# A change to a kernel

A Trainium2 kernel in raw Bass. Each change is traced through the code before it is run; then its result is given, and at the end why.

## The inputs

The reference program's inputs, by name, type and shape:

~~~text
x: float32 [4, 96, 56, 56]
L0_conv_w_qkv: float32 [144, 96]
L0_conv_w_proj: float32 [96, 48]
L0_conv_b_proj: float32 [96]
L1_conv_w_in: float32 [384, 96]
L1_conv_conv_w: float32 [192, 1, 3, 3]
L1_conv_conv_b: float32 [192]
L1_conv_x_proj_weight: float32 [8, 38, 192]
L1_conv_dt_projs_weight: float32 [8, 192, 6]
L1_conv_dt_projs_bias: float32 [8, 192]
L1_conv_A_logs: float32 [1536, 16]
L1_conv_Ds: float32 [1536]
L1_conv_ln_w: float32 [192]
L1_conv_ln_b: float32 [192]
L1_conv_w_out: float32 [96, 192]
L2_conv_w1: float32 [192, 96]
L2_conv_b1: float32 [192]
L2_conv_w2: float32 [96, 192]
L2_conv_b2: float32 [96]
L2_conv_ln_w: float32 [96]
L2_conv_ln_b: float32 [96]
L3_conv_in_proj_w: float32 [384, 96]
L3_conv_conv_w: float32 [192, 1, 3, 3]
L3_conv_conv_b: float32 [192]
L3_conv_x_proj_w: float32 [4, 38, 192]
L3_conv_dt_proj_w: float32 [4, 192, 6]
L3_conv_dt_proj_b: float32 [4, 192]
L3_conv_A_log: float32 [4, 192, 16]
L3_conv_Ds: float32 [4, 192]
L3_conv_ln_g: float32 [192]
L3_conv_ln_b: float32 [192]
L3_conv_c1_w: float32 [384, 192, 1, 1]
L3_conv_c1_b: float32 [384]
L3_conv_bn1_g: float32 [384]
L3_conv_bn1_b: float32 [384]
L3_conv_bn1_m: float32 [384]
L3_conv_bn1_v: float32 [384]
L3_conv_c2_w: float32 [384, 1, 3, 3]
L3_conv_c2_b: float32 [384]
L3_conv_bn2_g: float32 [384]
L3_conv_bn2_b: float32 [384]
L3_conv_bn2_m: float32 [384]
L3_conv_bn2_v: float32 [384]
L3_conv_c3_w: float32 [96, 384, 1, 1]
L3_conv_c3_b: float32 [96]
L3_conv_se1_w: float32 [48, 96]
L3_conv_se1_b: float32 [48]
L3_conv_se2_w: float32 [96, 48]
L3_conv_se2_b: float32 [96]
~~~

## The kernel

This version passes the check below. Parts that the changes do not touch are left out, as marked.

~~~python
from contextlib import ExitStack
import numpy as np
import concourse.bass as bass
from concourse import mybir
F32 = mybir.dt.float32
BF16 = mybir.dt.bfloat16
ALU = mybir.AluOpType
ACT = mybir.ActivationFunctionType
AX = mybir.AxisListType
H = W = 56
L = H * W
T = 448
NT = L // T
C = 96
NI = 4
class Chip:
    def __init__(self, nc, ctx, D):
        self.nc, self.D, self.names = nc, D, 0
        self.PS = ctx.enter_context(nc.psum_tensor("PS", [128, 8, 512], F32))
    def sb(self, ctx, name, shape, dt=F32):
        self.names += 1
        return ctx.enter_context(self.nc.sbuf_tensor(f"{name}_{self.names}", shape, dt))
    def sem(self, ctx, name):
        self.names += 1
        return ctx.enter_context(self.nc.semaphore(f"{name}_{self.names}"))
# ... lines 26 to 32 left out
class Sems:
    def __init__(self, chip, ctx):
        self.chip, self.ctx, self.held = chip, ctx, []
    def __call__(self, name):
        s = self.chip.sem(self.ctx, name)
        self.held.append(s)
        return s
    def zero(self):
        nums = sorted(s.num for s in self.held)
        runs = []
        for n in nums:
            if runs and runs[-1][1] == n:
                runs[-1][1] = n + 1
            else:
                runs.append([n, n + 1])
        for a, b in runs:
            self.chip.nc.all_engine_barrier(sems_to_clear=range(a, b))
def view(t, off, dims, parts=None):
    base = t[:] if not isinstance(t, bass.AP) else t
    p = list(base.ap[0])
    if parts is not None:
        p[1] = parts
# ... lines 55 to 88 stand in the diff
                            ("mean96", [C, C], F32), ("sel", [C, 16, 128], BF16), ("identb", [128, 128], BF16), ("nidentb", [128, 128], BF16),
                            ("nident", [128, 128], F32),
                            ("ones", [128, 128], F32), ("eps5", [128, 1], F32), ("one", [128, 1], F32),
                            ("mone", [128, 1], F32), ("lneps", [128, 1], F32)):
        K[name] = chip.sb(ctx, name, shape, dt)
    with ExitStack() as c2:
        sems = Sems(chip, c2)
        ld = sems("const_ld")
        wide = chip.sb(c2, "selw", [C, 16, 128])
        def sp(e):
            for name in ("ident", "gn", "blk", "mean96"):
                e.dma_start(K[name][:], D[name]).then_inc(ld, 16)
            e.dma_start(wide[:], D["sel"]).then_inc(ld, 16)
            e.wait_ge(ld, 80)
        def dve(e):
            e.memset(K["ones"][:], 1.0)
            e.memset(K["eps5"][:], 1e-5)
            e.memset(K["one"][:], 1.0)
            e.memset(K["mone"][:], -1.0)
            e.memset(K["lneps"][:], 13.815510557964274)
            e.wait_ge(ld, 80)
            e.tensor_copy(K["identb"][:], K["ident"][:])
            e.tensor_scalar(K["nident"][:], K["ident"][:], -1.0, None, ALU.mult)
            e.tensor_scalar(K["nidentb"][:], K["ident"][:], -1.0, None, ALU.mult)
            e.tensor_copy(K["sel"][:], wide[:])
# ... lines 114 to 119 left out
NG, NS = 3 * NI, 13 * NT
# ... lines 121 to 124 left out
def max_units(at):
    return range(at * 175 // NS, (at + 1) * 175 // NS)
def prep_items(at):
    return [f for f in range(PREP) if 3 * f // 2 + 1 == at]
def finish_item(at):
    if 35 <= at < 35 + 2 * NT:
        return ("scale" if (at - 35) % 2 == 0 else "add"), (at - 35) // 2
    return {9: ("out", 0), 22: ("recip", 0)}.get(at, (None, 0))
def bank7_uses():
# ... lines 134 to 147 left out
    last = None
    for g in range(NG):
        b, h = divmod(g, 3)
        for at in range(NS):
            if last is not None:
                use("comb", *last)
                last = None
            m = g * NS + at - 3
            if m >= 0 and m % 13 == 12:
                last = divmod(m // 13, NT)
            what, qc = finish_item(at)
            if g and what == "add":
                use("add", g - 1, qc)
            if h == 1 and b + 1 < NI:
                for f in prep_items(at):
# ... lines 163 to 170 left out
def attention(chip, K, D, src, dst, scr):
    PS = chip.PS
    scale = float(C) ** -0.5
    B7 = bank7_uses()
    with ExitStack() as ctx:
        sb = lambda n, s, d=F32: chip.sb(ctx, n, s, d)
# ... lines 177 to 179 left out
        xres, xg = sb("xres", [C, 2, L]), sb("xg", [C, L])
# ... lines 181 to 193 left out
        small = sb("small", [128, 8])
        s_, m_, v_, r_ = (small[0:C, i:i + 1] for i in range(4))
        pm = PS[0:C, 7, 0:1]
        sems = Sems(chip, ctx)
        w_ld, xg_ld = sems("w_ld"), sems("xg_ld")
        x_ld = [sems("x_ld") for _ in range(2)]
        ones, v_one = sems("ones"), sems("v_one")
        b7_full, b7_free = sems("b7_full"), sems("b7_free")
        gn_dve, gn_act = sems("gn_dve"), sems("gn_act")
# ... lines 203 to 211 left out
        def pe(e):
            def norm(b, f):
                k = B7["norm", b, f]
                if f == 1:
                    e.wait_ge(gn_dve, 4 * b + 1)
                    e.wait_ge(b7_free, k)
                    e.matmul(pm, K["gn"][:], s_, start=True, stop=True).then_inc(b7_full, 1)
                else:
                    e.wait_ge(gn_act, b + 1)
                    e.wait_ge(b7_free, k)
                    e.matmul(pm, K["gn"][:], v_, start=True, stop=True).then_inc(b7_full, 1)
            def qk(b, t):
                e.wait_ge(gn_dve, 4 * b + 4)
                e.wait_ge(b7_free, B7["qk", b, t])
                e.matmul(PS[0:C, 7, 0:T], wqk[:], xg[:, t * T:t * T + T], start=True, stop=True).then_inc(b7_full, 1)
            def values(b, t):
                k0, kn = KT[t]
                e.wait_ge(b7_free, B7["v", b, t])
                e.matmul(PS[0:kn, 7, 0:48], xg[:, k0:k0 + kn], wv[:], start=True, stop=True).then_inc(b7_full, 1)
# ... lines 231 to 247 left out
            def rows(g, i):
# ... lines 249 to 251 left out
                tiles = range(4 * i, min(4 * i + 4, 25))
# ... lines 253 to 257 left out
            def pv(m):
                g, at = divmod(m, NS)
# ... lines 260 to 286 left out
            last = None
            for g in range(NG):
# ... lines 289 to 293 left out
                for at in range(NS):
# ... lines 295 to 306 left out
                    if last is not None:
                        combine(*last)
                        last = None
# ... lines 310 to 313 left out
                    elif m >= 0 and m % 13 == 12:
                        pv(m)
                        last = divmod(m // 13, NT)
# ... lines 317 to 332 left out
        def act(e):
# ... lines 334 to 383 left out
            last = None
            for g in range(NG):
                b, h = divmod(g, 3)
                for at in range(NS):
# ... lines 388 to 393 left out
                    e.activation(Pr[0:kn, n % NPR, 0:nt, :], PS[0:kn, 2 * (n % 2):2 * (n % 2) + nt, 0:T], ACT.Exp,
                                 scale=scale).then_inc(s_exp, 1)
                    if last is not None:
                        combine(*last)
                        last = None
                    if n >= 3 and (n - 3) % 13 == 12:
                        out(n - 3)
                        last = divmod((n - 3) // 13, NT)
# ... lines 402 to 409 left out
        def dve(e):
            def prep(b, f):
                x = xg[:]
                if f == 0:
                    e.wait_ge(xg_ld, 16 * (b + 1))
                    e.reduce_sum(s_, x, axis=AX.X).then_inc(gn_dve, 1)
                elif f == 1:
                    e.wait_ge(b7_full, B7["norm", b, 1] + 1)
                    e.tensor_copy(m_, pm).then_inc(b7_free, 1)
                elif f == 2:
                    e.wait_ge(b7_free, B7["norm", b, 1] + 1)
                    e.tensor_scalar(x, x, m_, None, ALU.subtract).then_inc(gn_dve, 1)
                elif f == 5:
                    e.wait_ge(b7_free, B7["norm", b, 4] + 1)
                    e.reciprocal(s_, r_).then_inc(gn_dve, 1)
                elif f == 6:
                    e.wait_ge(gn_dve, 4 * b + 3)
                    e.tensor_scalar(x, x, s_, None, ALU.mult).then_inc(gn_dve, 1)
                elif 8 <= f < 8 + 2 * NT:
                    t = (f - 8) // 2
                    cols = slice(t * T, t * T + T)
                    if f % 2 == 0:
                        e.wait_ge(qk_hi, NT * b + t + 1)
                        e.tensor_tensor(rem[:, t % 2, :], PS[0:C, 7, 0:T], parts[0][:, cols],
                                        ALU.subtract).then_inc(b7_free, 1)
                    else:
                        e.wait_ge(qk_mid, NT * b + t + 1)
                        e.tensor_tensor(parts[2][:, cols], rem[:, t % 2, :], parts[1][:, cols],
                                        ALU.subtract).then_inc(qk_low, 1)
            def maximum(g, u):
# ... lines 440 to 442 left out
                e.tensor_reduce(mx[0:qn, t, i:i + 1], PS[0:qn, 5 + n % 2, 0:T], AX.X, ALU.max).then_inc(mx_red, 1)
            def negative(g):
                steps = 5 * g
                e.wait_ge(mx_red, 175 * (g + 1))
                e.tensor_reduce(mr[:], mx[:], AX.X, ALU.max).then_inc(summed, 1)
                e.wait_ge(summed, steps + 1)
                e.tensor_scalar(mr[:], mr[:], -1.0, None, ALU.mult).then_inc(summed, 1)
# ... lines 450 to 454 left out
                e.tensor_tensor(mr2[:], mr[:], nm[:, :, 0], ALU.subtract).then_inc(summed, 1)
# ... lines 456 to 458 left out
                e.tensor_tensor(nm[:, :, 2], mr2[:], nm[:, :, 1], ALU.subtract).then_inc(neg, 1)
            def finish(g, what, qc):
                b, h = divmod(g, 3)
                cols = slice(qc * T, qc * T + T)
                if what == "recip":
                    e.wait_ge(den_in, 16 * (g + 1))
                    e.reciprocal(dn[:], dn[:]).then_inc(recip, 1)
                elif what == "scale":
                    e.wait_ge(recip_in, 16 * (g + 1))
                    if g or qc >= 2:
                        back = divmod(g * NT + qc - 2, NT)
                        e.wait_ge(b7_full, B7["add", back[0], back[1]] + 1)
                    e.tensor_tensor(oh[:, qc % 2, :], ost[0:16, g % 2, cols], rb[:, cols], ALU.mult).then_inc(scaled, 1)
                elif what == "add":
                    x = xres[:, b % 2, cols]
                    e.wait_ge(b7_full, B7["add", g, qc] + 1)
                    if h == 0:
                        e.wait_ge(x_ld[b % 2], 16 * (b // 2 + 1))
                        e.scalar_tensor_tensor(out=x, in0=PS[0:C, 7, 0:T], scalar=bp[:], in1=x, op0=ALU.add,
                                               op1=ALU.add).then_inc(b7_free, 1)
                    else:
                        e.wait_ge(b7_free, B7["add", g - 1, qc] + 1)
                        e.tensor_tensor(x, PS[0:C, 7, 0:T], x, ALU.add).then_inc(b7_free, 1)
# ... lines 482 to 492 left out
            for g in range(NG):
                b, h = divmod(g, 3)
                for at in range(NS):
# ... lines 496 to 499 left out
                    if g:
                        finish(g - 1, what, qc)
                    for u in units:
                        maximum(g + 1, u)
                    if h == 1 and b + 1 < NI:
                        for f in prep_items(at):
# ... lines 506 to 508 left out
            finish(NG - 1, "recip", 0)
            for qc in range(NT):
                finish(NG - 1, "scale", qc)
                finish(NG - 1, "add", qc)
        def pool(e):
            e.memset(V[:], 1.0).then_inc(v_one, 1)
        def sp(e):
            def load_g(b):
                if b:
                    e.wait_ge(b7_full, B7["v", b - 1, 24] + 1)
                e.dma_start(xg[:], src[b]).then_inc(xg_ld, 16)
            def load(b):
                if b >= 2:
                    e.wait_ge(x_out[b % 2], 16 * NT * (b // 2))
                e.dma_start(xres[:, b % 2, :], src[b]).then_inc(x_ld[b % 2], 16)
            def stack(g):
# ... lines 525 to 530 left out
                for j, (a, c) in enumerate([(0, 0), (0, 1), (1, 0), (1, 1), (0, 2), (2, 0)]):
# ... lines 532 to 534 left out
            def finish(g, what, qc):
                b, h = divmod(g, 3)
                d0, d1 = scr[2 * (g % 2)], scr[2 * (g % 2) + 1]
                if what == "out":
                    e.wait_ge(b7_free, B7["comb", g, NT - 1] + 1)
                    e.dma_start(d0, ost[16:17, g % 2, :]).then_inc(den_out, 16)
                    e.wait_ge(den_out, 16 * (g + 1))
                    if g:
                        e.wait_ge(recip_out, 16 * g)
                    e.dma_start(dn[:], d0.rearrange("a (p f) -> (a p) f", p=112)).then_inc(den_in, 16)
                elif what == "recip":
                    e.wait_ge(recip, g + 1)
                    e.dma_start(d1.rearrange("a (p f) -> (a p) f", p=112), dn[:]).then_inc(recip_out, 16)
                    e.wait_ge(recip_out, 16 * (g + 1))
                    if g:
                        e.wait_ge(scaled, NT * g)
                    e.dma_start(rb[:], d1.broadcast_to([16, L])).then_inc(recip_in, 16)
                elif what == "add" and h == 2:
                    cols = slice(qc * T, qc * T + T)
                    e.wait_ge(b7_free, B7["add", g, qc] + 1)
                    e.dma_start(dst[b][:, cols], xres[:, b % 2, cols]).then_inc(x_out[b % 2], 16)
            for t, k in ((wqk, "wqk"), (wv, "wv"), (wp, "wp"), (bp, "bp"), (comb, "comb")):
                e.dma_start(t[:], D[k]).then_inc(w_ld, 16)
# ... lines 558 to 561 left out
            for g in range(NG):
# ... lines 563 to 569 left out
                for at in range(NS):
                    what, qc = finish_item(at)
                    if g:
                        finish(g - 1, what, qc)
# ... lines 574 to 576 left out
            finish(NG - 1, "out", 0)
            finish(NG - 1, "recip", 0)
            for qc in range(NT):
                finish(NG - 1, "add", qc)
            for b in range(2):
                e.wait_ge(x_out[b], 16 * NT * 2)
                e.wait_ge(x_ld[b], 32)
        chip.stage(pe, act, dve, pool, sp)
        sems.zero()
def pieces(order, j, w):
    j8 = 8 * j
    if order == 0:
        return [(j8 * w, [[w, 8], [1, 56]], 0, [[56, 8], [1, 56]])]
    if order == 1:
        return [(j8, [[1, 8], [w, 56]], 0, [[56, 8], [1, 56]])]
    step, n1 = (w + 1, 56 - j8) if order == 2 else (w - 1, j8 + 1)
    wrap = -56 if order == 2 else 56
    out = [(j8, [[1, 8], [step, n1]], 0, [[56, 8], [1, n1]])]
    if n1 < 56:
        out.append((j8 + wrap + n1 * step, [[1, 8], [step, 56 - n1]], n1, [[56, 8], [1, 56 - n1]]))
    return out
def run_dims(off, dims, rev):
    return (T - 1 - off, [[-s, n] for s, n in dims]) if rev else (off, dims)
def mirrored(off, dims, ro, rd):
    back = lambda o, ds: o + sum((k - 1) * s for s, k in ds)
    return back(off, dims), [[-s, k] for s, k in dims], T - 1 - back(ro, rd), rd
class Layer:
    def __init__(self, pre, ratio, scans, width, dup):
# ... lines 605 to 619 stand in the diff
        dy, dx = k // 3, k % 3
        x = pad[:, c, 8 * t + dy:8 * t + dy + 8, dx:dx + 56]
        if k == 0:
            e.tensor_scalar(o, x, cw[:, c, 0:1], None, ALU.mult).then_inc(done, 1)
        else:
# ... lines 625 to 688 stand in the diff
                    if t:
# ... lines 690 to 737 stand in the diff
                    e.dma_start(zd[pair, :, c - 3, t * T:t * T + T], zst[:, c - 3, :]).then_inc(z_out[c - 3], 16)
            for c in range(3):
# ... lines 740 to 745 stand in the diff
    NK, ratio = len(lay.scans), lay.ratio
    ON_DVE = 1 if ratio else 2
    NBS = 5 if ratio else 6
    HB, YB, XB = (3, 4, 7) if ratio else (2, 4, 7)
    NA, NW = (4, 3) if ratio else (2, 0)
    NQS = NK * NT
    NG = 16 * NQS
    NU = 3 * NG
    n = H * w
    X = PS[:, XB, 0:T]
    def use(q, what, c=0):
        return 7 * q + {"proj": 0, "delta": 1, "total": 4}[what] + c
    def tile(q):
        k, j = divmod(q, NT)
        order, rev = lay.scans[k]
        return k, j, order, rev, (NT - 1 - j if rev else j)
    with ExitStack() as ctx:
        sb = lambda n, s, d=F32: chip.sb(ctx, n, s, d)
# ... lines 764 to 784 left out
        sems = Sems(chip, ctx)
# ... lines 786 to 802 left out
        def pe(e):
# ... lines 804 to 813 left out
            def pre_delta(q, c):
                e.wait_ge(x_free, use(q, "delta", c))
                e.matmul(X, dw[:, q // NT % 2, c, :], dts[:], start=True, stop=True).then_inc(x_full, 1)
            def total(q, c):
# ... lines 818 to 822 left out
                e.matmul(X, K["ident"][:], du[:, s, c, :], start=True, stop=False)
                e.matmul(X, K["nident" if ratio else "ident"][:], w1[:, c, :], start=False, stop=False)
                e.wait_ge(logd, 3 * q + c + 1)
                e.matmul(X, K["ident"][:], logs(q)[:, c, :], start=False, stop=False)
                e.matmul(X, K["ident"][:], dl[:, s, c, :], start=False, stop=True).then_inc(x_full, 1)
# ... lines 828 to 839 left out
            def gather_n(g):
                q, nn = divmod(g, 16)
                for c in range(3):
# ... lines 843 to 848 left out
                    e.matmul(PS[:, YB + c, 0:T], K["ident"][:], Hc[:, g % NHC, c, :], start=False,
                             stop=(nn == 15)).then_inc(y_done, 1)
            def seed(q, c):
                k, j, order, rev, jj = tile(q)
# ... lines 853 to 872 left out
        def act(e):
            def gather(q, c):
                k, j, order, rev, jj = tile(q)
# ... lines 876 to 882 left out
            def keep_rows(q):
                if q:
                    e.wait_ge(rows_out, 32 * q)
                e.activation(rows[:], PS[0:64, XB, 0:T], ACT.Copy).then_inc(x_free, 1)
# ... lines 887 to 897 left out
            def positive(q, c):
                s, k = q % 2, q // NT
                e.activation(dl[:, s, c, :], X, ACT.Relu, bias=db[:, k, c:c + 1]).then_inc(x_free, 1)
            def expo(q, c):
                d = du[:, q % 2, c, :]
                e.wait_ge(x_free, use(q, "delta", c) + 1)
                e.activation(d, d, ACT.Exp, scale=-1.0).then_inc(expd, 1)
            def one_plus(q, c):
# ... lines 906 to 908 left out
                e.activation(w1[:, c, :], du[:, q % 2, c, :], ACT.Identity, bias=K["one"][:]).then_inc(onep, 1)
            def minus_w(q, c):
                e.wait_ge(onep, 3 * q + c + 1)
                e.activation(w1[:, c, :], w1[:, c, :], ACT.Identity, scale=-1.0, bias=K["one"][:]).then_inc(minus, 1)
            def loga(q, c):
# ... lines 914 to 916 left out
                e.activation(logs(q)[:, c, :], du[:, q % 2, c, :], ACT.Ln, bias=K["one"][:]).then_inc(logd, 1)
            def delta(q, c):
                e.wait_ge(x_full, use(q, "total", c) + 1)
                e.activation(dl[:, q % 2, c, :], X, ACT.Copy).then_inc(x_free, 1)
# ... lines 921 to 941 left out
            def merge(q, c):
                k, j, order, rev, jj = tile(q)
# ... lines 944 to 948 left out
            def decay(u):
# ... lines 950 to 954 left out
                e.activation(decay_at(u), dl[:, q % 2, c, :], ACT.Exp, scale=A[:, q // NT, c, nn:nn + 1]).then_inc(a_done, 1)
            def weight(u):
# ... lines 957 to 961 left out
                e.activation(PS[:, u % NW, 0:T], cs[:, q % 2, c, :], ACT.Tanh, scale=A2[:, q // NT, c, nn:nn + 1],
                             bias=K["lneps"][:]).then_inc(w_done, 1)
            def keep_psum(g):
                nn = g % 16
                e.wait_ge(h_done, ON_DVE * (g + 1))
                e.activation(st[:, nn, 0:ON_DVE], PS[:, HB:HB + ON_DVE, T - 1], ACT.Copy).then_inc(st_done, 1)
# ... lines 968 to 981 left out
            made = 0
# ... lines 983 to 1182 left out
class NormGate:
    def __init__(self, chip, sb, sems, K, yacc, w, zd, pair, lg, lb):
        self.PS, self.K, self.yacc, self.w = chip.PS, K, yacc, w
        self.src, self.lg, self.lb = zd[pair], lg, lb
        self.ysum, self.sqsum = sb("ysum", [128, 2, T]), sb("sqsum", [128, 2, T])
        self.sq, self.z = sb("sq", [128, 2, 3, T]), sb("z", [128, 2, 3, T])
        self.sd, self.rs = sb("sd", [112, 2, 8]), sb("rs", [112, 2, 8])
        self.wide = sb("wide", [112, 2, 4, 128])
        self.z_ld = [sems("z_ld") for _ in range(2)]
        self.summed, self.mean_mm, self.centred = sems("summed"), sems("mean_mm"), sems("centred")
        self.squared, self.sq_summed, self.var_mm = sems("squared"), sems("sq_summed"), sems("var_mm")
        self.rooted, self.inverse, self.widened = sems("rooted"), sems("inverse"), sems("widened")
        self.spread_mm, self.scaled, self.shifted, self.gated = (sems(n) for n in ("spread_mm", "scaled", "shifted", "gated"))
# ... lines 1196 to 1237 left out
    def act_root(self, e, t):
# ... lines 1239 to 1241 left out
        e.activation(self.sd[:, t % 2, :], self.PS[0:112, 6, 0:8], ACT.Sqrt,
                     bias=self.K["eps5"][0:112, :]).then_inc(self.rooted, 1)
# ... lines 1244 to 1288 left out
def tail1(chip, K, D, pair, src, dst, yacc, zd):
    PS, w = chip.PS, L1.width
    with ExitStack() as ctx:
        sb = lambda n, s, d=F32: chip.sb(ctx, n, s, d)
        wo, lg, lb = sb("wo", [128, 2, 3, C]), sb("lg", [128, 3]), sb("lb", [128, 3])
        xr, yo = sb("xr", [C, 4, T]), sb("yo", [C, 4, T])
        sems = Sems(chip, ctx)
# ... lines 1296 to 1298 left out
        x_ld, y_out = ([sems(s) for _ in range(4)] for s in ("x_ld", "y_out"))
        def pe(e):
            def out(t, i):
                u = 2 * t + i
                if u == 0:
                    e.wait_ge(w_ld, 32)
                e.wait_ge(norm.gated, t + 1)
                if u >= 4:
                    e.wait_ge(added, u - 3)
                for c in range(3):
                    a = e.matmul(PS[0:C, u % 4, 0:T], wo[:, i, c, :], norm.y(c, t), start=(c == 0), stop=(c == 2))
                a.then_inc(out_mm, 1)
            for r in range(NT + 3):
                if r < NT:
                    norm.pe_mean(e, r)
                if 0 <= r - 1 < NT:
                    norm.pe_var(e, r - 1)
                if r >= 3:
                    out(r - 3, 0)
                if 0 <= r - 1 < NT:
                    norm.pe_spread(e, r - 1)
                if r >= 3:
                    out(r - 3, 1)
        def act(e):
            e.wait_ge(l_ld, 32)
            for r in range(NT + 2):
                if r >= 2:
                    norm.act_shift(e, r - 2)
                if r < NT:
                    norm.act_square(e, r)
                if 0 <= r - 1 < NT:
                    norm.act_root(e, r - 1)
                    norm.act_widen(e, r - 1)
        def dve(e):
            def add(t, i):
                u = 2 * t + i
                s = u % 4
                e.wait_ge(out_mm, u + 1)
                e.wait_ge(x_ld[s], 16 * (u // 4 + 1))
                if u >= 4:
                    e.wait_ge(y_out[s], 16 * (u // 4))
                e.tensor_tensor(yo[:, s, :], PS[0:C, s, 0:T], xr[:, s, :], ALU.add).then_inc(added, 1)
            norm.dve_sum(e, 0)
            e.memset(wo[:], 0.0).then_inc(wo_zero, 1)
            e.wait_ge(l_ld, 32)
            for r in range(NT + 3):
                if r + 1 < NT:
                    norm.dve_sum(e, r + 1)
                if r < NT:
                    norm.dve_centre(e, r)
                if 0 <= r - 1 < NT:
                    norm.dve_inverse(e, r - 1)
                if r >= 4:
                    add(r - 4, 1)
                if 0 <= r - 1 < NT:
                    norm.dve_scale(e, r - 1)
                if r >= 3:
                    add(r - 3, 0)
            add(NT - 1, 1)
        def pool(e):
            for r in range(NT + 2):
                if r < NT:
                    norm.pool_sum(e, r)
                if r >= 2:
                    norm.pool_gate(e, r - 2)
# ... lines 1364 to 1392 left out
class Fold:
    def __init__(self, sb, sems, name, K, bias):
        self.K, self.bias = K, bias
        self.t, self.o = sb(name, [128, 4, 3]), sb(name + "o", [128, 2, 3])
        self.root, self.step = sems("root"), sems("step")
    def act(self, e):
        e.activation(self.o[:, 0], self.t[:, 3], ACT.Sqrt, bias=self.K["eps5"][:]).then_inc(self.root, 1)
    def dve(self, e):
        t, o = self.t, self.o
        e.wait_ge(self.root, 1)
        e.reciprocal(o[:, 1], o[:, 0]).then_inc(self.step, 1)
        e.wait_ge(self.step, 1)
        e.tensor_tensor(o[:, 0], o[:, 1], t[:, 0], ALU.mult).then_inc(self.step, 1)
        e.wait_ge(self.step, 2)
        e.tensor_tensor(o[:, 1], self.bias, t[:, 2], ALU.subtract).then_inc(self.step, 1)
        e.wait_ge(self.step, 3)
        e.tensor_tensor(o[:, 1], o[:, 1], o[:, 0], ALU.mult).then_inc(self.step, 1)
        e.wait_ge(self.step, 4)
        e.tensor_tensor(o[:, 1], o[:, 1], t[:, 1], ALU.add).then_inc(self.step, 1)
# ... lines 1412 to 1416 left out
def tail3(chip, K, D, pair, src, dst, yacc, zd):
    PS, w = chip.PS, L3.width
    NK = 2 * NT
    with ExitStack() as ctx:
        sb = lambda n, s, d=F32: chip.sb(ctx, n, s, d)
        lg, lb = sb("lg", [128, 3]), sb("lb", [128, 3])
        b1, b2 = sb("b1", [128, 3]), sb("b2", [128, 3])
        w1, cw, w3 = sb("w1", [128, 2, 3, 384]), sb("cw", [128, 3, 9]), sb("w3", [128, 3, C])
        diag = sb("diag", [128, 9, 128])
        c3b, s1w, s1b = sb("c3b", [C, 1]), sb("s1w", [C, 48]), sb("s1b", [48, 1])
        s2w, s2b = sb("s2w", [48, C]), sb("s2b", [C, 1])
        pad = sb("pad", [128, 3, 58, 58])
        cv = sb("cv", [128, 2, 3, T])
        acc = sb("acc", [128, 2, 3, T])
        t3, xr = sb("t3", [C, 2, L]), sb("xr", [C, L])
        sums, sm, s1, s2 = sb("sums", [C, 2, NT]), sb("sm", [C, 1]), sb("s1", [48, 1]), sb("s2", [C, 1])
        sems = Sems(chip, ctx)
# ... lines 1434 to 1436 left out
        l_ld, w1_zero, w1_ld, w_ld, x_ld = sems("l_ld"), sems("w1_zero"), sems("w1_ld"), sems("w_ld"), sems("x_ld")
        pad_zero, diag_ready = sems("pad_zero"), sems("diag_ready")
        full, drained, tapped = sems("full"), sems("drained"), sems("tapped")
# ... lines 1440 to 1447 left out
        def pe(e):
# ... lines 1449 to 1460 left out
            def tap(k):
# ... lines 1462 to 1465 left out
                for j in range(9):
                    dy, dx = j // 3, j % 3
# ... lines 1468 to 1506 left out
        def act(e):
            def drain(k, c):
                t = k % NT
                u = place[k, c]
                if u == 0:
                    e.wait_ge(pad_zero, 1)
                    e.wait_ge(folds[0].step, 5)
                if k >= NT:
                    e.wait_ge(tapped, 9 * tap_groups(min(k - NT + 1, NT - 1)))
                    e.wait_ge(relued, min(k - NT + 2, NT))
                e.wait_ge(full, u + 1)
                e.activation(pad[:, c, 1 + 8 * t:9 + 8 * t, 1:57], rows8(PS[:, u % 4, 0:T]), ACT.Relu,
                             scale=bn1[:, 0, c:c + 1], bias=bn1[:, 1, c:c + 1]).then_inc(drained, 1)
            def relu(k):
# ... lines 1521 to 1525 left out
                if k in PE_TAPS:
                    u = place[k, "tap"]
                    e.wait_ge(full, u + 1)
                    e.activation(cv[:, v, 2, :], PS[:, u % 4, 0:T], ACT.Relu, scale=bn2[:, 0, 2:3],
                                 bias=bn2[:, 1, 2:3]).then_inc(drained, 1)
                chunks = range(2 if k in PE_TAPS else 3)
                for c in chunks:
                    e.wait_ge(tapped, 9 * (tap_group(k, c) + 1))
                    a = e.activation(cv[:, v, c, :], acc[:, v, c, :], ACT.Relu, scale=bn2[:, 0, c:c + 1],
                                     bias=bn2[:, 1, c:c + 1])
                a.then_inc(relued, 1)
            def keep(k):
                i, t = divmod(k, NT)
                e.wait_ge(red_mm, k + 1)
                e.activation(t3[:, i, t * T:t * T + T], PS[0:C, 4, 0:T], ACT.Identity, bias=c3b[:],
                             accum_out=sums[:, i, t:t + 1]).then_inc(reduced, 1)
# ... lines 1542 to 1618 left out
        def pool(e):
            for r in range(NT + 2):
                if r < NT:
                    norm.pool_sum(e, r)
                if r == 0:
                    edges(e, pad, pad_zero)
                    e.wait_ge(w_ld, 112)
                    for k in range(9):
                        a = e.tensor_scalar(diag[:, k, :], K["ident"][:], cw[:, 2, k:k + 1], None, ALU.mult)
                    a.then_inc(diag_ready, 1)
                if 0 <= r - 2 < NT:
                    norm.pool_gate(e, r - 2)
# ... lines 1631 to 1654 left out
    for pair in range(2):
# ... lines 1656 to 1662 left out
QR, QC = 8, 14
# ... lines 1664 to 1668 left out
def window(i, j):
    r0, r1 = max(QR * i - 7, 0), min(QR * i + 14, 55)
    c0, c1 = max(QC * j - 7, 0), min(QC * j + 20, 55)
    return r0, r1 - r0 + 1, c0, c1 - c0 + 1
def key_blocks(i, j):
    r0, nr, _, w = window(i, j)
    if i == 0:
        full = [(q, w * (4 * q - 3), 4 * w) for q in (1, 2, 3)]
# ... lines 1677 to 1694 left out
def local(chip, K, D, src, dst, scr):
    PS = chip.PS
    order, ahead, counts = {}, {}, [0, 0, 0]
# ... lines 1698 to 1705 left out
    with ExitStack() as ctx:
        sb = lambda n, s, d=F32: chip.sb(ctx, n, s, d)
# ... lines 1708 to 1711 left out
        xg = sb("xg", [C, L])
# ... lines 1713 to 1717 left out
        S, R, E = sb("S", [112, 2, 616]), sb("R", [112, 2, 616]), sb("E", [112, 2, 616])
# ... lines 1719 to 1721 left out
        small = sb("small", [128, 8])
        s_, m_, v_, r_ = (small[0:C, i:i + 1] for i in range(4))
        sems = Sems(chip, ctx)
        w_ld, xg_ld, zeroed = sems("w_ld"), sems("xg_ld"), sems("zeroed")
        gn_dve, gn_act = sems("gn_dve"), sems("gn_act")
# ... lines 1727 to 1740 left out
        def bank(b, name):
            return {0: 7, 1: 5, 2: 6}[KINDS[name]] if b == 0 else 7
        def full(name):
# ... lines 1744 to 1748 left out
        def keys(i, j):
            r0, nr, c0, w = window(i, j)
            return slice(r0, r0 + nr), slice(c0, c0 + w)
        def pe(e):
            def before(b, what):
# ... lines 1754 to 1758 left out
                P = bank(b, name)
# ... lines 1760 to 1862 left out
        def act(e):
            def before(b, what):
# ... lines 1865 to 1872 left out
                P = bank(b, name)
# ... lines 1874 to 1898 left out
            def exponent(n):
# ... lines 1900 to 1908 left out
                e.activation(e8[:, s, :], m8[:, s, :], ACT.Exp, bias=nb[:, s:s + 1],
                             accum_out=den[:, s, 0:1]).then_inc(summed, 1)
# ... lines 1911 to 2073 left out
        def pool(e):
            def scale(b, u):
                c = NT * b + u
                cols = slice(u * T, u * T + T)
                e.wait_ge(rl_ld[c % 2], 32 * (c // 2 + 1))
                e.tensor_tensor(xn[:, b % 2, cols], xg[:, cols], rl[:, 1, c % 2, :], ALU.mult).then_inc(xn_ready, 1)
                e.tensor_tensor(xl[:, b % 2, cols], xl[:, b % 2, cols], rl[:, 0, c % 2, :], ALU.mult).then_inc(xl_ready, 1)
            def finish(g):
                e.wait_ge(biased, g + 1)
                e.wait_ge(xr_ld[g % 2], 16 * (g // 2 + 1))
                e.tensor_tensor(xr[:, g % 2, :], xr[:, g % 2, :], yo[:, g % 2, :], ALU.add).then_inc(y_ready, 1)
            def query(n):
                b, i, j = tile(n)
                if j == 0:
                    e.wait_ge(xn_ready, NT * b + i + 1)
                if n >= 4:
                    e.wait_ge(sim, n - 3)
                e.tensor_copy(qt[:, n % 4, :].rearrange("p (y x) -> p y x", x=QC),
                              grid(xn[:, b % 2, :])[:, QR * i:QR * i + QR, QC * j:QC * j + QC]).then_inc(q_ready, 1)
            for u in range(2):
                scale(0, u)
            for n in range(2):
                query(n)
            for r in range(STEPS + 14):
                b, s = divmod(r, NTL)
                if r + 2 < NT:
                    scale(0, r + 2)
                if b + 1 < NI and SCALE <= s < SCALE + NT:
                    scale(b + 1, s - SCALE)
                if r + 2 < STEPS:
                    query(r + 2)
                if band_step(r, 10) is not None:
                    finish(band_step(r, 10))
# ... lines 2107 to 2190 left out
def program(nc, D, x, out, stages=(0, 1, 2, 3)):
    with ExitStack() as ctx:
        chip = Chip(nc, ctx, D)
        K = prologue(chip, ctx, D)
        xd = x.rearrange("b c h w -> b c (h w)")
        od = out.rearrange("b c h w -> b c (h w)")
        zd = nc.dram_tensor("zscratch", (2, 128, 3, L), F32, kind="Internal").ap()
# ... lines 2198 to 2293 left out
    D = {n: nc.dram_tensor(f"in_{n}", a.shape, F32, kind="ExternalInput").ap() for n, a in arrays.items()}
# ... lines 2295 to 2304 left out
~~~

## The check

Each version is built for the chip and then run in the instruction-level simulator with its race detector on. The run must end, and the outputs must be finite and agree with the reference within bounds. A version can fail by a data race, a semaphore race, a deadlock, NaN or inf, wrong values, a read of memory that it has not written, or a refusal by the build. The simulator fills memory that was never written with NaN and refuses most reads of bytes that still belong to an earlier tile.

## Change 1, to the kernel above

~~~diff
--- before.py
+++ after.py
@@ -55,34 +55,6 @@
     return bass.AP(base.tensor, base.offset + off, [p] + [list(d) for d in dims])
 def rows8(ap):
     return ap.rearrange("p (a b) -> p a b", b=56)
-class Norm:
-    def __init__(self, chip, sems, K, small, bank):
-        self.PS, self.K, self.small = chip.PS, K, small
-        self.dv, self.mm, self.ac = sems("gn_dve"), sems("gn_mm"), sems("gn_act")
-        self.pm = self.PS[0:C, bank, 0:1]
-        self.s, self.m, self.v, self.r = (small[0:C, i:i + 1] for i in range(4))
-    def pe(self, e, k, gn):
-        e.wait_ge(self.dv, 5 * k + 1)
-        e.matmul(self.pm, gn, self.s, start=True, stop=True).then_inc(self.mm, 1)
-        e.wait_ge(self.ac, 2 * k + 1)
-        e.matmul(self.pm, gn, self.v, start=True, stop=True).then_inc(self.mm, 1)
-    def act(self, e, k, x, junk):
-        e.wait_ge(self.dv, 5 * k + 3)
-        e.activation(junk, x, ACT.Square, accum_out=self.v).then_inc(self.ac, 1)
-        e.wait_ge(self.mm, 2 * k + 2)
-        e.activation(self.r, self.pm, ACT.Sqrt, bias=self.K["eps5"][0:C, :]).then_inc(self.ac, 1)
-    def dve(self, e, k, x):
-        if k:
-            e.wait_ge(self.dv, 5 * k)
-        e.reduce_sum(self.s, x, axis=AX.X).then_inc(self.dv, 1)
-        e.wait_ge(self.mm, 2 * k + 1)
-        e.tensor_copy(self.m, self.pm).then_inc(self.dv, 1)
-        e.wait_ge(self.dv, 5 * k + 2)
-        e.tensor_scalar(x, x, self.m, None, ALU.subtract).then_inc(self.dv, 1)
-        e.wait_ge(self.ac, 2 * k + 2)
-        e.reciprocal(self.s, self.r).then_inc(self.dv, 1)
-        e.wait_ge(self.dv, 5 * k + 4)
-        e.tensor_scalar(x, x, self.s, None, ALU.mult).then_inc(self.dv, 1)
 def prologue(chip, ctx, D):
     K = {}
     for name, shape, dt in (("ident", [128, 128], F32), ("gn", [C, C], F32), ("blk", [128, 128], F32),
@@ -605,15 +577,9 @@
         self.pre, self.ratio, self.scans, self.width, self.dup = pre, ratio, scans, width, dup
 L1 = Layer("l1", False, [(0, False), (1, False), (0, True), (1, True), (2, False), (3, False), (2, True), (3, True)], 64, 8)
 L3 = Layer("l3", True, [(0, False), (0, True), (1, False), (1, True)], 56, 0)
-VT = [(0, 1, 2, 3, 5), (0, 1, 2, 3, 5), (0, 1, 3, 5)]
 def edges(e, pad, done):
     e.memset(view(pad, 0, [[58 * 58, 3], [57 * 58, 2], [1, 58]]), 0.0)
     e.memset(view(pad, 58, [[58 * 58, 3], [58, 56], [57, 2]]), 0.0).then_inc(done, 1)
-def diagonals(e, K, diag, cw, done):
-    for c in range(3):
-        for k in range(9):
-            a = e.tensor_scalar(diag[:, c, k, :], K["ident"][:], cw[:, c, k:k + 1], None, ALU.mult)
-    a.then_inc(done, 1)
 def taps(e, acc, pad, cw, c, t, done, group):
     o = rows8(acc)
     for k in range(9):
@@ -625,64 +591,91 @@
             e.wait_ge(done, 9 * group + k)
             e.scalar_tensor_tensor(out=o, in0=x, scalar=cw[:, c, k:k + 1], in1=o, op0=ALU.mult,
                                    op1=ALU.add).then_inc(done, 1)
+class SplitTaps:
+    RING = 4
+    def __init__(self, sb, sems, pad, cw):
+        self.tmp, self.acc = sb("tmp", [128, self.RING, T]), sb("pacc", [128, 2, T])
+        self.pad, self.cw = pad, cw
+        self.made, self.used = sems("made"), sems("used")
+    def act(self, e, c, t, g, j):
+        n = 9 * g + j
+        if n >= self.RING:
+            g0, j0 = divmod(n - self.RING, 9)
+            e.wait_ge(self.used, 8 * g0 + max(j0, 1))
+        x = self.pad[:, c, 8 * t + j // 3:8 * t + j // 3 + 8, j % 3:j % 3 + 56]
+        e.activation(rows8(self.tmp[:, n % self.RING, :]), x, ACT.Copy,
+                     scale=self.cw[:, c, j:j + 1]).then_inc(self.made, 1)
+    def pool(self, e, g):
+        acc = self.acc[:, g % 2, :]
+        for j in range(1, 9):
+            n = 9 * g + j
+            e.wait_ge(self.made, n + 1)
+            if j > 1:
+                e.wait_ge(self.used, 8 * g + j - 1)
+            e.tensor_tensor(acc, self.tmp[:, (n - 1) % self.RING, :] if j == 1 else acc, self.tmp[:, n % self.RING, :],
+                            ALU.add).then_inc(self.used, 1)
+    def done(self, g):
+        return 8 * g + 8
+FRONT_TAPS = ("DGDDGDD", "GDDGDDG", "DPDPGPP")
 def front(chip, K, D, lay, pair, src, xc, zd):
     PS, pre, w = chip.PS, lay.pre, lay.width
-    tiles = [(t, c) for c0 in (0, 3) for t in range(NT) for c in range(c0, c0 + 3)]
-    order = [(c, t) for c in range(3) for t in (0, 2, 1, 4, 3, 6, 5)]
+    tiles = [(t, c) for c in range(3) for t in range(NT)] + [(t, c) for t in range(NT) for c in range(3, 6)]
+    groups = {who: [(c, t) for c in range(3) for t in range(NT) if FRONT_TAPS[c][t] == who] for who in "DGP"}
     with ExitStack() as ctx:
         sb = lambda n, s, d=F32: chip.sb(ctx, n, s, d)
         win = sb("win", [C, 384])
         cw, cb = sb("cw", [128, 3, 9]), sb("cb", [128, 3])
-        diag = sb("diag", [128, 3, 9, 128])
+        diag = sb("diag", [128, 9, 128])
         xg = [sb(f"xg{i}", [C, L]) for i in range(2)]
         pad = sb("pad", [128, 3, 58, 58])
         zst = sb("zst", [128, 3, T])
-        acc = sb("acc", [128, 6, T])
+        acc = sb("acc", [128, 4, T])
         junk = sb("junk", [C, L], BF16)
-        small = sb("small", [128, 8])
+        small = sb("small", [C, 2, 4])
         sems = Sems(chip, ctx)
         w_ld = sems("w_ld")
         x_ld = [sems("x_ld") for _ in range(2)]
-        gnorm = Norm(chip, sems, K, small, 7)
+        gn_sum, gn_mm, gn_mean, gn_act, gn_done = (sems(s) for s in ("gn_sum", "gn_mm", "gn_mean", "gn_act", "gn_done"))
         pad_zero, diag_ready = sems("pad_zero"), sems("diag_ready")
         full, drained = sems("full"), sems("drained")
-        tapped, tap_free = sems("tapped"), sems("tap_free")
+        tapped, ready = sems("tapped"), sems("ready")
+        split = SplitTaps(sb, sems, pad, cw)
         z_out = [sems("z_out") for _ in range(3)]
         def image(c, t):
             return view(xc, c * H * w + 8 * t * w, [[w, 8], [1, 56]])
+        def rows_in(c, t):
+            return NT * c + min(t + 1, NT - 1) + 1
         def pe(e):
             for i in range(2):
-                gnorm.pe(e, i, K["gn"][:])
-            e.wait_ge(gnorm.dv, 10)
+                s, m, v, r = (small[:, i, j:j + 1] for j in range(4))
+                e.wait_ge(gn_sum, i + 1)
+                e.matmul(PS[0:C, 4 + i, 0:1], K["gn"][:], s, start=True, stop=True).then_inc(gn_mm, 1)
+                e.wait_ge(gn_act, 2 * i + 1)
+                e.matmul(PS[0:C, 6 + i, 0:1], K["gn"][:], v, start=True, stop=True).then_inc(gn_mm, 1)
+            e.wait_ge(gn_done, 4)
             e.wait_ge(w_ld, 48)
-            n = 0
-            for t, c in tiles:
+            for n, (t, c) in enumerate(tiles):
                 if n >= 4:
                     e.wait_ge(drained, n - 3)
                 for i in range(2):
                     a = e.matmul(PS[64 * i:64 * i + 64, n % 4, 0:T], win[:, 64 * c:64 * c + 64],
                                  xg[i][:, t * T:t * T + T], start=True, stop=True)
                 a.then_inc(full, 1)
-                n += 1
             e.wait_ge(diag_ready, 1)
-            for c, t in order:
-                if t in VT[c]:
-                    continue
+            for n, (c, t) in enumerate(groups["P"], len(tiles)):
                 e.wait_ge(drained, n - 3)
                 for k in range(9):
                     dy, dx = k // 3, k % 3
-                    a = e.matmul(PS[:, n % 4, 0:T], diag[:, c, k, :],
-                                 pad[:, c, 8 * t + dy:8 * t + dy + 8, dx:dx + 56], start=(k == 0), stop=(k == 8))
+                    a = e.matmul(PS[:, n % 4, 0:T], diag[:, k, :], pad[:, c, 8 * t + dy:8 * t + dy + 8, dx:dx + 56],
+                                 start=(k == 0), stop=(k == 8))
                 a.then_inc(full, 1)
-                n += 1
         def act(e):
-            for i in range(2):
-                gnorm.act(e, i, xg[i][:], junk[:])
-            e.wait_ge(pad_zero, 1)
-            n = 0
-            for t, c in tiles:
+            def drain(n):
+                t, c = tiles[n]
                 e.wait_ge(full, n + 1)
                 if c < 3:
+                    if n == 0:
+                        e.wait_ge(pad_zero, 1)
                     e.activation(pad[:, c, 1 + 8 * t:9 + 8 * t, 1:57], rows8(PS[:, n % 4, 0:T]),
                                  ACT.Copy).then_inc(drained, 1)
                 else:
@@ -690,48 +683,83 @@
                         e.wait_ge(z_out[c - 3], 16 * t)
                     e.activation(zst[:, c - 3, :], PS[:, n % 4, 0:T],
                                  ACT.Copy if lay.ratio else ACT.Silu).then_inc(drained, 1)
-                n += 1
-            v = 0
+            def finish(who, g):
+                c, t = groups[who][g]
+                if who == "D":
+                    e.wait_ge(tapped, 9 * (g + 1))
+                    x, done = acc[:, g % 4, :], ready
+                elif who == "G":
+                    e.wait_ge(split.used, split.done(g))
+                    x, done = split.acc[:, g % 2, :], ready
+                else:
+                    n = len(tiles) + g
+                    e.wait_ge(full, n + 1)
+                    x, done = PS[:, n % 4, 0:T], drained
+                e.activation(image(c, t), rows8(x), ACT.Silu, bias=cb[:, c:c + 1]).then_inc(done, 1)
+            for i in range(2):
+                s, m, v, r = (small[:, i, j:j + 1] for j in range(4))
+                e.wait_ge(gn_mean, i + 1)
+                e.activation(junk[:], xg[i][:], ACT.Square, bias=m, scale=-1.0, accum_out=v).then_inc(gn_act, 1)
+                e.wait_ge(gn_mm, 2 * i + 2)
+                e.activation(r, PS[0:C, 6 + i, 0:1], ACT.Sqrt, bias=K["eps5"][0:C, :]).then_inc(gn_act, 1)
             e.wait_ge(w_ld, 48)
-            for c, t in order:
-                if t in VT[c]:
-                    e.wait_ge(tapped, 9 * (v + 1))
-                    e.activation(image(c, t), rows8(acc[:, v % 6, :]), ACT.Silu,
-                                 bias=cb[:, c:c + 1]).then_inc(tap_free, 1)
-                    v += 1
-                else:
-                    e.wait_ge(full, n + 1)
-                    e.activation(image(c, t), rows8(PS[:, n % 4, 0:T]), ACT.Silu,
-                                 bias=cb[:, c:c + 1]).then_inc(drained, 1)
-                    n += 1
+            for n in range(3):
+                drain(n)
+            at, where = 3, finishes(groups)
+            for m in range(9 * len(groups["G"])):
+                g, j = divmod(m, 9)
+                c, t = groups["G"][g]
+                while at < rows_in(c, t):
+                    drain(at)
+                    at += 1
+                if j == 0:
+                    e.wait_ge(drained, rows_in(c, t))
+                split.act(e, c, t, g, j)
+                if at < len(tiles):
+                    drain(at)
+                    at += 1
+                for who, k in where.get(m, []):
+                    finish(who, k)
+            for who, k in where["last"]:
+                finish(who, k)
         def dve(e):
             for i in range(2):
+                s, m, v, r = (small[:, i, j:j + 1] for j in range(4))
                 e.wait_ge(x_ld[i], 16)
-                gnorm.dve(e, i, xg[i][:])
+                e.reduce_sum(s, xg[i][:], axis=AX.X).then_inc(gn_sum, 1)
+                e.wait_ge(gn_mm, 2 * i + 1)
+                e.tensor_copy(m, PS[0:C, 4 + i, 0:1]).then_inc(gn_mean, 1)
+                e.wait_ge(gn_act, 2 * i + 2)
+                e.reciprocal(s, r).then_inc(gn_done, 1)
+                e.wait_ge(gn_done, 2 * i + 1)
+                e.wait_ge(gn_mean, i + 1)
+                e.tensor_scalar(xg[i][:], xg[i][:], m, s, ALU.subtract, ALU.mult).then_inc(gn_done, 1)
             e.wait_ge(w_ld, 48)
-            e.wait_ge(drained, 3 * NT)
-            v = 0
-            for c, t in order:
-                if t in VT[c]:
-                    if v >= 6:
-                        e.wait_ge(tap_free, v - 5)
-                    taps(e, acc[:, v % 6, :], pad, cw, c, t, tapped, v)
-                    v += 1
+            for g, (c, t) in enumerate(groups["D"]):
+                e.wait_ge(drained, rows_in(c, t))
+                if g >= 4:
+                    e.wait_ge(ready, finished_after(groups, "D", g - 4))
+                taps(e, acc[:, g % 4, :], pad, cw, c, t, tapped, g)
         def pool(e):
             edges(e, pad, pad_zero)
             e.wait_ge(w_ld, 48)
-            diagonals(e, K, diag, cw, diag_ready)
+            for k in range(9):
+                a = e.tensor_scalar(diag[:, k, :], K["ident"][:], cw[:, 2, k:k + 1], None, ALU.mult)
+            a.then_inc(diag_ready, 1)
+            for g in range(len(groups["G"])):
+                if g >= 2:
+                    e.wait_ge(ready, finished_after(groups, "G", g - 2))
+                split.pool(e, g)
             if lay.dup:
-                v = 0
+                e.wait_ge(ready, len(groups["D"]) + len(groups["G"]))
+                e.wait_ge(drained, len(tiles) + len(groups["P"]))
                 for c in range(3):
-                    v += len(VT[c])
-                    e.wait_ge(tap_free, v)
                     e.tensor_copy(view(xc, c * H * w + 56, [[w, 56], [1, 8]]), view(xc, c * H * w, [[w, 56], [1, 8]]))
         def sp(e):
+            for i in range(2):
+                e.dma_start(xg[i][:], src[2 * pair + i]).then_inc(x_ld[i], 16)
             for t, k in ((win, "win"), (cw, "cw"), (cb, "cb")):
                 e.dma_start(t[:], D[pre + k]).then_inc(w_ld, 16)
-            for i in range(2):
-                e.dma_start(xg[i][:], src[2 * pair + i]).then_inc(x_ld[i], 16)
             for n, (t, c) in enumerate(tiles):
                 if c >= 3:
                     e.wait_ge(drained, n + 1)
@@ -740,6 +768,21 @@
                 e.wait_ge(z_out[c], 16 * NT)
         chip.stage(pe, act, dve, pool, sp)
         sems.zero()
+def finishes(groups):
+    out, last = {}, 9 * len(groups["G"]) - 1
+    for who, step, late in (("D", 5.4, 4), ("G", 9, 4)):
+        for g in range(len(groups[who])):
+            m = int(step * (g + 1)) + late
+            out.setdefault(m if m <= last else "last", []).append((who, g))
+    out.setdefault("last", []).extend(("P", g) for g in range(len(groups["P"])))
+    return out
+def finished_after(groups, who, g):
+    where, n = finishes(groups), 0
+    for m in list(range(9 * len(groups["G"]))) + ["last"]:
+        for k in where.get(m, []):
+            n += k[0] != "P"
+            if k == (who, g):
+                return n
 NHC, NTR, NH = 3, 3, 3
 def scans(chip, K, D, lay, pair, xc, yacc, bcd):
     PS, pre, w = chip.PS, lay.pre, lay.width
~~~

### Trace

1. The diff by hunk.
 - `Norm` is removed (semaphores `gn_dve`, `gn_mm`, `gn_act`, bank 7).
 - `VT` and `diagonals` are removed.
 - `SplitTaps` is added: `tmp` [128,4,448], `pacc` [128,2,448], semaphores `made` and `used`.
 - `front` gets new `tiles` and `groups`. `diag` shrinks to [128,9,128], `acc` to 4 slots, `small` becomes [C,2,4].
 - The group norm is inlined with five semaphores and banks 4 to 7.
 - ACT, DVE, PE, Pool and SP bodies are rewritten around `drained`, `ready`, `tapped`, `used`.
 - `finishes` and `finished_after` compute the ACT schedule.

2. Removed names. Does printed code still use `Norm`, `VT` or `diagonals`? `attention` and `local` declare their own `gn_dve`; `tail3` writes its own nine-diagonal loop in `pool`. `edges` and `taps` survive. Lines left out cannot be checked; no printed line needs the removed names.

3. Group norm, image 0.
 - DVE waits `x_ld[0]` 16, sums into `s`, `gn_sum` 1. PE writes bank 4, `gn_mm` 1. DVE copies `m`, `gn_mean` 1.
 - ACT waits that, runs Square of `m - x` with `accum_out=v`, `gn_act` 1. PE writes bank 6, `gn_mm` 2. ACT takes the root into `r`, `gn_act` 2.
 - DVE waits 2, reciprocal into `s`, `gn_done` 1, waits it and `gn_mean`, then scales.
 
 Image 1 uses columns `small[:, 1, ...]`, banks 5 and 7, and counts 2, 3, 4, 2. Is `xg` overwritten while ACT still squares it? `e.wait_ge(gn_act, 2 * i + 2)` lies after the Square. Is `junk` written twice without order? ACT's wait on `gn_mm` 2 lies behind PE's wait on `gn_act` 1. Each `s`, `m`, `v`, `r` is written before its first read, and the old `s` has been read by PE before `gn_mm` reaches the value DVE waits on. `(x-m)*s` equals the old two steps; the square loses nothing by the sign. PE starts tiles at `gn_done` 4. The bank used by PE and the one read by DVE or ACT are ordered or differ, as the Trainium skill's PSUM page requires by bank and quadrant.

4. Tile counts. Tiles 0 to 20 are (t,c) with n = 7c+t; 21 to 41 are the z tiles. `rows_in(c,t)` is 7c+min(t+1,6)+1: (0,0) gives 2, (1,3) gives 12, (2,6) gives 21. Tap rows 8t to 8t+9 of `pad` need image tiles t-1, t, t+1, exactly those drained. Edge cells come from Pool's `edges`; ACT's wait on `pad_zero` at n = 0 precedes every `drained`, so DVE and PE inherit it.

5. Groups from `FRONT_TAPS`. D: (0,0),(0,2),(0,3),(0,5),(0,6),(1,1),(1,2),(1,4),(1,5),(2,0),(2,2), which is 11. G: (0,1),(0,4),(1,0),(1,3),(1,6),(2,4), which is 6. P: (2,1),(2,3),(2,5),(2,6), which is 4. The sum is 21, so every chunk of `xc` is written once, and `diag` of channel block 2 alone suffices for P.

6. ACT schedule; `last` index is 53. D finishes fall at m = 9,14,20,25,31,36,41,47,52 and two at "last"; G at 13,22,31,40,49 and one at "last". `ready` counts are D0 1, G0 2, D1 3, D2 4, G1 5, D3 6, D4 7, G2 8, D5 9, G3 10, D6 11, D7 12, G4 13, D8 14, D9 15, D10 16, G5 17. Both D and G finishes increment `ready`: can a wait be met by a different one? All come from ACT, which the Trainium skill describes as strict FIFO, and `finished_after` walks the same order, D4 before G2 at m = 31. Each count names one instruction.

7. The ring. n = 4 waits `used` 1, since add j = 1 reads both slots 0 and 1. n = 13 frees n-4 = 9, g0 = 1, j0 = 0: `used` 9. n = 53 frees 49, g0 = 5, j0 = 4: `used` 44. Add j of group g gives 8g+j, so each wait names the last reader of the slot. Pool waits `made` n+1 and, for j above 1, its own prior add.

8. Can ACT and Pool lock? Pool group 2 waits `ready` 2 (m = 13); ACT first needs group 2's add at n = 22. Group 3 waits 5 (m = 22), needed by ACT at n = 31. Group 4 waits 8 (m = 31), needed at 40. Group 5 waits 10 (m = 40), needed at 49. G finishes come four trips after their last tap; G0 at m = 13 needs `used` 8, fed by `made` 9. `pacc` reuse is guarded by those same `ready` waits. No cycle appears.

9. DVE: D4 waits `ready` 1 before reusing slot 0, D8 waits 7, D10 waits 11. ACT's finish of D4 at m = 31 needs `tapped` 45, and D4 needs only D0's finish and `drained` 7. By m = 9 ACT has drained 13 tiles, so each `rows_in` is met long before its finish; D10 needs 18.

10. Drains. Three go first, then at least one a trip, so 42 are drained by m = 38, before any P finish. PE at n = 42 waits `drained` 39, so tile 38 has left bank 2, the bank of 42; n = 45 waits 42. P finishes lift `drained` to 46. z tiles: `zst` reuse waits `z_out` 16t, and SP stores after `drained` n+1. SP's loop holds no ACT dependency other than the drain itself.

11. Pool's duplication waits `ready` 17 and `drained` 46, covering all of `xc`. `diag_ready` still guards `diag`; ACT and DVE wait `w_ld` 48 before `cw` or `cb`.

12. Legality and space. Pool's adds touch SBUF only. Each core reads the partitions it wrote. ACT's `Copy` with a `[128,1]` pointer scale matches the skill's ScalarE page, which allows scale as a per-partition operand. Space: `diag` falls by 9216 bytes, `acc` by 3584; `tmp` adds 7168 and `pacc` 3584, so the total shrinks by about 2 KiB.

13. Weighing. No fault was found. The riskiest new access is ACT's overwrite of a `tmp` slot while Pool may still add from it, closed by `e.wait_ge(self.used, 8 * g0 + max(j0, 1))`. The remaining doubt is builder treatment of the scaled `Copy` and left-out uses of removed names. The forecast is a pass.

Verdict before the run: it passes the check (chance of passing: 87 in 100).

### Result

The version passed the check. It also gave the right result on a Trainium2 chip.

## Why change 1 passed

A near version failed with a data race:

~~~text
RaceCondition: Single-core race (core 0)
READ(pad_88) without proper synchronization with prior op WRITE(pad_88) which is Activation instruction #1513, but this READ is only synchronized with Activation instructions through #1512.
Prior Instruction I-21987 : ACT Activation wait:S[pad_zero_101]>=1 out=[dt.float32@pad_88_set+59:[[10092, 128], [58, 8], [1, 56]]] in=[dt.float32@PS_set:[[4096, 128], [1, 448]], 0, 1, 0] func=ActivationFunctionType.Copy  update:S[drained_104]++1
[cut]
~~~

From that version to this one:

~~~diff
--- before.py
+++ after.py
@@ -713,4 +713,6 @@
                     drain(at)
                     at += 1
+                if j == 0:
+                    e.wait_ge(drained, rows_in(c, t))
                 split.act(e, c, t, g, j)
                 if at < len(tiles):
~~~

The riskiest place is ScalarE reading back what ScalarE has just written. `drain` writes image rows into `pad` and increments `drained`; `split.act` then reads `pad` for the first of nine taps. At m = 0 the group is (0,1), so `rows_in` is 3, and tiles 0, 1 and 2 were issued immediately before it. Issue order on the queue does not make those writes visible. The line that does is `if j == 0:` with `e.wait_ge(drained, rows_in(c, t))`. One wait per group suffices, because `rows_in` covers every tile that any of the group's nine taps reads. The later groups wait for 6, 9, 12, 14 and 20.

The near version lacked only those two lines. Its message gives the prior write as an Activation `Copy` at `pad_88_set+59` waiting `pad_zero_101`. That is `drain(0)`: row 1, column 1, the only drain with that wait. The unsynchronised READ is likely the first `split.act`; the printed part does not name it.

The rule comes from the message. The Trainium skill's ScalarE page says back-to-back ACTIVATEs overlap by about 93 ns. Its VectorE page reports a ScalarE accumulator result read stale by the next operation. The near version on the chip: not run.

The trace in hindsight. The forecast was right. Step 4 computed the right `rows_in` counts, but the trace never tested ScalarE's own read of `pad`: it had only "DVE and PE inherit it", and step 13 chose the `tmp` ring as riskiest. So the deciding wait went unmentioned. Step 8 is false at "G finishes come four trips after their last tap": group 0's last tap is m = 8 and its finish is m = 13, five trips; the no-cycle finding stands. Recounted and correct are the groups 11, 6 and 4, the `ready` order to 17, the ring waits 1, 9 and 44, and the 2048 bytes saved. The pass settles step 13's doubts about the scaled `Copy` and removed names. Step 2 rested partly on left-out lines.

To carry over. When a change makes ScalarE read a buffer that ScalarE itself filled shortly before, find the semaphore wait covering the last needed write, since queue order alone does not satisfy the race detector.
